# A change to a kernel

A Trainium2 kernel in Tile. Each change is traced through the code before it is run; then its result is given, and at the end why.

## The inputs

From the reference program:

~~~python
kernel_name = 'mk_recurrent_d1_jaxref_r4_e6d03b'
_drawn_inputs = setup_inputs
def setup_inputs(seed: int=0):
    np.random.seed(seed)
    _w = jnp.asarray
    def _L0_attn_setup():
        import jax, jax.numpy as jnp
        import numpy as np
        B, S, D = (8, 512, 256)
        key = jax.random.key(seed)
        k1, k2, k3, k4 = jax.random.split(key, 4)
        x = jax.random.normal(k1, (B, S, D), dtype=jnp.float32)
        W0 = jax.random.normal(k2, (D, D), dtype=jnp.float32) / jnp.sqrt(jnp.float32(D))
        Wkv = jax.random.normal(k3, (2 * D, D), dtype=jnp.float32) / jnp.sqrt(jnp.float32(D))
        bkv = jax.random.normal(k4, (2 * D,), dtype=jnp.float32) * 0.01
        eta = jnp.float32(0.1)
        return {'x': x, 'W0': W0, 'Wkv': Wkv, 'bkv': bkv, 'eta': eta}
    _L0_attn_in = _L0_attn_setup()
    def _L0_ffn_setup():
        import jax, jax.numpy as jnp
        import numpy as np
        HIDDEN = 256
        NUM_EXPERTS = 16
        TOP_K = 6
        EPS = 1e-10
        key = jax.random.key(seed)
        k1, k2, k3, k4 = jax.random.split(key, 4)
        tokens = jax.random.normal(k1, (4, 512, HIDDEN), dtype=jnp.float32)
        bound = 1.0 / np.sqrt(HIDDEN)
        router_w = jax.random.uniform(k2, (NUM_EXPERTS, HIDDEN), jnp.float32, -bound, bound)
        router_b = jax.random.uniform(k3, (NUM_EXPERTS,), jnp.float32, -bound, bound)
        expert_w = jax.random.normal(k4, (NUM_EXPERTS, HIDDEN, HIDDEN), dtype=jnp.float32) / np.sqrt(HIDDEN)
        return {'tokens': tokens, 'router_w': router_w, 'router_b': router_b, 'expert_w': expert_w}
    _L0_ffn_in = _L0_ffn_setup()
    _d = {'L0_attn_x': _L0_attn_in['x'], 'L0_attn_W0': _L0_attn_in['W0'], 'L0_attn_Wkv': _L0_attn_in['Wkv'], 'L0_attn_bkv': _L0_attn_in['bkv'], 'L0_attn_eta': _L0_attn_in['eta'], 'L0_ffn_router_w': _L0_ffn_in['router_w'], 'L0_ffn_router_b': _L0_ffn_in['router_b'], 'L0_ffn_expert_w': _L0_ffn_in['expert_w']}
    _x0 = _d['L0_attn_x']
    _d['L0_attn_x'] = jax.random.normal(jax.random.fold_in(jax.random.key(seed), 1), (8, 1024, 256), dtype=_x0.dtype)
    del _x0
    return _d
def setup_inputs(seed=0):
    import zlib
    import numpy as np
    out = dict(_drawn_inputs(seed))
    spreads = {}
    factors = {'L0_attn_bkv': 200.0}
    for name, (base, spread) in spreads.items():
        noise = np.random.default_rng([zlib.crc32(name.encode()), seed]).standard_normal(out[name].shape)
        drawn = base * np.exp(spread * noise) if base else spread * noise
        out[name] = jnp.asarray(drawn.astype(out[name].dtype))
    for name, factor in factors.items():
        out[name] = (out[name] * factor).astype(out[name].dtype)
    return out
~~~

## The kernel

This version passes the check below.

~~~python
from contextlib import ExitStack, nullcontext
import concourse.bass as bass
import concourse.tile as tile
from concourse import mybir
from concourse.masks import make_identity
from concourse._compat import with_exitstack
F32 = mybir.dt.float32
F32R = mybir.dt.float32r
AF = mybir.ActivationFunctionType
ALU = mybir.AluOpType
AX = mybir.AxisListType
PSUM = bass.MemoryType.PSUM
P = 128
Q = 32
TOP_K = 6
LN_EPS = 1e-5
EPS = 1e-10
ABSENT = -3.0e38
TAKEN = 3.0e38
GROUP = 4
AHEAD = 5
BY_PE = 4
BY_ACT = 8
ON_ACT = (1, 3, 5, 7, 9, 11)
@with_exitstack
def ttt_moe_kernel(
    ctx: ExitStack,
    tc: tile.TileContext,
    x: bass.AP,
    w0: bass.AP,
    wkv: bass.AP,
    bkv: bass.AP,
    eta: bass.AP,
    router_w: bass.AP,
    router_b: bass.AP,
    expert_w: bass.AP,
    out: bass.AP,
):
    nc = tc.nc
    B, S, D = x.shape
    NE = router_w.shape[0]
    KD = D // P
    TS = P // B
    NT = S // TS
    NPAIR = NE // 2
    NVR = D + NE
    NQ = P // Q
    assert D == 2 * P and TS * B == P and NT * TS == S and B == 8 and TS == 16
    const = ctx.enter_context(tc.tile_pool(name="const", bufs=1))
    state = ctx.enter_context(tc.tile_pool(name="state", bufs=2))
    xin = ctx.enter_context(tc.tile_pool(name="xin", bufs=10))
    prep = ctx.enter_context(tc.tile_pool(name="prep", bufs=AHEAD + 1))
    group = ctx.enter_context(tc.tile_pool(name="group", bufs=2))
    work = ctx.enter_context(tc.tile_pool(name="work", bufs=2))
    small = ctx.enter_context(tc.tile_pool(name="small", bufs=4))
    dram = ctx.enter_context(tc.tile_pool(name="dram", bufs=3, space=bass.MemoryType.DRAM))
    ps_misc = ctx.enter_context(tc.tile_pool(name="ps_misc", bufs=2, space=PSUM))
    ps_solve = ctx.enter_context(tc.tile_pool(name="ps_solve", bufs=1, space=PSUM))
    ps_exp = ctx.enter_context(tc.tile_pool(name="ps_exp", bufs=3, space=PSUM))
    ps_rec = ctx.enter_context(tc.tile_pool(name="ps_rec", bufs=1, space=PSUM))
    counts = [1, 1, 2]
    while sum(counts) < NT:
        counts.append(min(GROUP, NT - sum(counts)))
    where = []
    for n, c in enumerate(counts):
        where += [(n, sum(counts[:n]), j) for j in range(c)]
    x_tiles = {}
    def load(i):
        if i % 2 == 0:
            x_tiles[i // 2] = xin.tile([P, KD, D], F32, tag="in", name=f"x_{i // 2}")
        nc.sync.dma_start(
            out=x_tiles[i // 2][:, i % 2, :],
            in_=x[:, i * TS : (i + 1) * TS, :].rearrange("b t d -> t b d"),
        )
    def x_tile(i):
        return x_tiles[i // 2][:, i % 2, :]
    def solving(name):
        return ps_solve.tile([P, 512], F32, tag="solve", name=name)
    def misc(name):
        return ps_misc.tile([P, 512], F32, tag="misc", name=name)
    raws = {}
    def fetch_expert(e):
        raws[e] = xin.tile([P, KD, D], F32, tag="in", name=f"raw_{e}")
        nc.sync.dma_start(out=raws[e], in_=expert_w[e].rearrange("(k p) f -> p k f", p=P))
    load(0)
    r_raw = const.tile([NE, D], F32)
    nc.sync.dma_start(out=r_raw, in_=router_w)
    w_raw = const.tile([P, 2 * KD, D], F32)
    nc.sync.dma_start(out=w_raw[:, KD:, :], in_=wkv[D:, :].rearrange("(c p) d -> p c d", p=P))
    fetch_expert(0)
    fetch_expert(1)
    bias = const.tile([P, NVR], F32)
    nc.sync.dma_start(out=bias[:, D:], in_=router_b.partition_broadcast(P))
    eta_sb = const.tile([P, 1], F32)
    nc.sync.dma_start(out=eta_sb, in_=eta.partition_broadcast(P))
    fetch_expert(2)
    fetch_expert(3)
    nc.sync.dma_start(out=bias[:, :D], in_=bkv[D:].partition_broadcast(P))
    ident = const.tile([P, P], F32)
    make_identity(nc, ident)
    neg_half = const.tile([P, 1], F32)
    nc.gpsimd.memset(neg_half, -0.5)
    def split(hi, lo, src, engine=None):
        nc.scalar.copy(hi, src)
        (engine or nc.vector).tensor_sub(lo, src, hi.bitcast(F32))
    w_vr = [const.tile([P, KD, NVR], F32R, tag=f"w_vr{n}", name=f"w_vr{n}") for n in range(2)]
    def transpose_w():
        for k in range(KD):
            t = misc(f"wtr_{k}")
            for c in range(KD):
                nc.tensor.transpose(
                    t[:, c * P : (c + 1) * P], w_raw[:, KD + c, k * P : (k + 1) * P], ident
                )
            nc.tensor.transpose(t[:, D : D + NE], r_raw[:, k * P : (k + 1) * P], ident[:NE, :NE])
            split(w_vr[0][:, k, :], w_vr[1][:, k, :], t[:, :NVR])
    wt_ps = ps_rec.tile([P, KD * D], F32, tag="wt_ps", name="wt_ps")
    def new_state(i):
        hi = state.tile([P, KD, D], F32R, tag="wt_hi", name=f"wt_hi_{i}")
        lo = state.tile([P, KD, D], F32R, tag="wt_lo", name=f"wt_lo_{i}")
        split(hi.rearrange("p k e -> p (k e)"), lo.rearrange("p k e -> p (k e)"), wt_ps)
        return hi, lo
    def first_state():
        for n in range(2 * KD):
            k, c = n // KD, n % KD
            nc.tensor.matmul(
                wt_ps[:, k * D + c * P : k * D + (c + 1) * P],
                lhsT=w_raw[:, c, k * P : (k + 1) * P], rhs=ident,
                start=(n == 0), stop=True, skip_group_check=True,
            )
        return new_state(0)
    we = [const.tile([P, KD, NE, D], F32R, tag=f"we{n}", name=f"we{n}") for n in range(2)]
    def split_experts(pair):
        for e in (2 * pair, 2 * pair + 1):
            split(we[0][:, :, e, :], we[1][:, :, e, :], raws.pop(e), nc.gpsimd if e % 2 else nc.vector)
    def at(b, size=Q):
        return slice(b * size, (b + 1) * size)
    class Prepared:
        pass
    tiles = {}
    def layernorm(i):
        q = tiles[i] = Prepared()
        xt = x_tile(i)
        st = small.tile([P, nc.vector.BN_STATS_DIM], F32, tag="st", name=f"st_{i}")
        nc.vector.bn_stats(st, xt)
        mv = small.tile([P, nc.vector.BN_AGGR_DIM], F32, tag="mv", name=f"mv_{i}")
        nc.vector.bn_aggr(mv, st)
        ve = small.tile([P, 1], F32, tag="ve", name=f"ve_{i}")
        nc.gpsimd.tensor_scalar_add(ve, mv[:, 1:2], LN_EPS)
        rstd = small.tile([P, 1], F32, tag="rstd", name=f"rstd_{i}")
        nc.gpsimd.tensor_tensor(rstd, ve, neg_half, ALU.pow)
        q.xn = work.tile([P, D], F32, tag="xn", name=f"xn_{i}", bufs=3)
        if i < BY_ACT:
            shift = small.tile([P, 1], F32, tag="shift", name=f"shift_{i}")
            nc.vector.scalar_tensor_tensor(shift, mv[:, 0:1], -1.0, rstd, op0=ALU.mult, op1=ALU.mult)
            nc.scalar.activation(q.xn, xt, AF.Identity, bias=shift, scale=rstd)
        else:
            nc.vector.tensor_scalar(q.xn, xt, mv[:, 0:1], rstd, ALU.subtract, ALU.mult)
        if i < BY_PE:
            return
        q.xT = work.tile([P, KD * P], F32, tag="xT", name=f"xT_{i}", bufs=3)
        xr = work.tile([P, D], F32, tag="xr", name=f"xr_{i}")
        nc.vector.transpose(
            xr.rearrange("p (c k t) -> p k c t", c=NQ, k=KD),
            q.xn.rearrange("p (k c t) -> p k c t", c=NQ, k=KD),
        )
        bounce = dram.tile([NQ, Q, NQ, KD * Q], F32, tag="bounce", name=f"bounce_{i}")
        nc.sync.dma_start(out=bounce.rearrange("b d c f -> (b d) (c f)"), in_=xr)
        for c in range(NQ):
            nc.sync.dma_start(
                out=q.xT[at(c), :].rearrange("p (b f) -> p b f", b=NQ),
                in_=bounce[:, :, c, :].rearrange("b d f -> d b f"),
            )
    def transpose_x(i):
        q = tiles[i]
        q.xT_two = prep.tile([P, KD, 2, P], F32R, tag="xT_two", name=f"xT_two_{i}")
        q.xT_hi, q.xT_lo = q.xT_two[:, :, 0, :], q.xT_two[:, :, 1, :]
        if i < BY_PE:
            t = misc(f"xtr_{i}")
            for k in range(KD):
                nc.tensor.transpose(t[:, k * P : (k + 1) * P], q.xn[:, k * P : (k + 1) * P], ident)
            split(q.xT_hi, q.xT_lo, t[:, : KD * P].rearrange("p (k t) -> p k t", k=KD))
        else:
            hi, lo = (a.rearrange("p k (b t) -> p k b t", b=NQ) for a in (q.xT_hi, q.xT_lo))
            split(hi, lo, q.xT.rearrange("p (b k t) -> p k b t", b=NQ, k=KD))
        q.xn_hi = prep.tile([P, D], F32R, tag="xn_hi", name=f"xn_hi_{i}")
        q.xn_lo = prep.tile([P, D], F32R, tag="xn_lo", name=f"xn_lo_{i}")
        split(q.xn_hi, q.xn_lo, q.xn, nc.gpsimd)
    def accumulate(o, hi, lo, rhs_hi, rhs_lo, first=True, **kw):
        terms = [t for a, b, r in zip(hi, lo, rhs_hi) for t in ((a, r), (b, r))]
        terms += zip(hi, rhs_lo)
        for m, (a, b) in enumerate(terms):
            nc.tensor.matmul(
                o, lhsT=a, rhs=b, start=first and m == 0, stop=(m == len(terms) - 1), **kw
            )
    def project(i, g, j):
        q = tiles[i]
        gram = misc(f"gram_{i}")
        for k in range(KD):
            nc.tensor.matmul(
                gram[:, : 2 * P], lhsT=q.xT_hi[:, k, :],
                rhs=q.xT_two[:, k, :, :].rearrange("p n t -> p (n t)"),
                start=(k == 0), stop=(k == KD - 1), skip_group_check=True,
            )
        q.gram, q.cross = gram, work.tile([P, P], F32R, tag="cross", name=f"cross_{i}")
        nc.scalar.copy(q.cross, gram[:, P : 2 * P])
        vr = misc(f"vr_{i}")
        accumulate(
            vr[:, :NVR],
            [q.xT_hi[:, k, :] for k in range(KD)], [q.xT_lo[:, k, :] for k in range(KD)],
            [w_vr[0][:, k, :] for k in range(KD)], [w_vr[1][:, k, :] for k in range(KD)],
        )
        nc.vector.tensor_add(g.lg[:, j, :NE], vr[:, D:NVR], bias[:, D:])
        q.vr = vr
    def project_end(i, g, j):
        q = tiles[i]
        nc.tensor.matmul(
            q.gram[:, :P], lhsT=q.cross, rhs=ident_r, start=False, stop=True, skip_group_check=True
        )
        xx = work.tile([P, P], F32, tag="xx", name=f"xx_{i}")
        with tc.high_priority() if j == g.count - 1 else nullcontext():
            nc.vector.tensor_add(xx, q.gram[:, :P], q.cross.bitcast(F32))
            nc.vector.tensor_mul(g.a[:, j, :, :], xx.unsqueeze(1).broadcast_to([P, 2, P]), masks)
        q.hv = prep.tile([P, D], F32, tag="hv", name=f"hv_{i}")
        nc.vector.scalar_tensor_tensor(
            q.hv, q.vr[:, :D], -0.5, half_b, op0=ALU.mult, op1=ALU.subtract
        )
    layernorm(0)
    transpose_w()
    ident_r = const.tile([P, P], F32R)
    nc.scalar.copy(ident_r, ident)
    ident_q = const.tile([P, Q], F32)
    for b in range(NQ):
        nc.scalar.copy(ident_q[at(b), :], ident[at(b), at(b)])
    neg_c = const.tile([P, 1], F32)
    nc.vector.tensor_scalar_mul(neg_c, eta_sb, -2.0 / (B * D))
    half_b = const.tile([P, D], F32)
    nc.scalar.mul(half_b, bias[:, :D], 0.5)
    ones = const.tile([P, P], F32)
    nc.gpsimd.memset(ones, 1.0)
    keep = const.tile([P, 2, P], F32)
    nc.gpsimd.affine_select(
        out=keep[:, 0, :], in_=ones, compare_op=ALU.is_ge, fill=0.0, base=-B,
        pattern=[[-B, TS], [0, B]], channel_multiplier=1,
    )
    nc.gpsimd.affine_select(
        out=keep[:, 1, :], in_=ones, compare_op=ALU.is_gt, fill=0.0, base=0,
        pattern=[[B, TS], [0, B]], channel_multiplier=-1,
    )
    masks = const.tile([P, 2, P], F32)
    nc.vector.tensor_scalar_mul(masks, keep, neg_c)
    u_full, t_half = [], []
    for n in range(2):
        u = const.tile([P, GROUP, P], F32, tag=f"u_{n}", name=f"u_{n}")
        nc.gpsimd.memset(u, 0.0)
        u_full.append(u)
        t = const.tile([P, GROUP // 2, P // 2], F32, tag=f"t_{n}", name=f"t_{n}")
        nc.gpsimd.memset(t, 0.0)
        t_half.append(t)
    stores = {}
    def open_group(n, first, count):
        m, j = first // GROUP, first % GROUP
        if j == 0:
            store = stores[m] = Prepared()
            store.a = group.tile([P, GROUP, 2, P], F32, tag="a", name=f"a_{m}")
            store.lg = group.tile([P, GROUP, NE + 2], F32, tag="lg", name=f"lg_{m}")
            nc.gpsimd.memset(store.lg[:, :, NE:], ABSENT)
            store.u, store.t = u_full[m % 2], t_half[m % 2]
            store.u_hi = group.tile([P, GROUP, P], F32R, tag="u_hi", name=f"u_hi_{m}")
            store.u_lo = group.tile([P, GROUP, P], F32R, tag="u_lo", name=f"u_lo_{m}")
            for name in ("q1", "q2", "uq", "tq", "z"):
                setattr(store, name, group.tile([P, GROUP, Q], F32, tag=name, name=f"{name}_{m}", bufs=1))
            store.z2 = group.tile([P, GROUP // 2, P // 2], F32, tag="z2", name=f"z2_{m}", bufs=1)
        g = Prepared()
        g.n, g.first, g.count = n, first, count
        for name, t in vars(stores[m]).items():
            if name in ("t", "z2"):
                setattr(g, name, t)
            else:
                setattr(g, name, t[:, j : j + count])
        g.halves = []
        for odd in range(2):
            js = [n for n in range(count) if (j + n) % 2 == odd]
            if js:
                g.halves.append((odd, slice(js[0], js[-1] + 1, 2), slice((j + js[0]) // 2, (j + js[-1]) // 2 + 1)))
        g.half_of = [((j + n) % 2, (j + n) // 2) for n in range(count)]
        return g
    def gates(g):
        n, c = g.n, g.count
        def wide(name, w=NE, bufs=2):
            return group.tile([P, GROUP, w], F32, tag=name, name=f"{name}_{n}", bufs=bufs)[:, :c, :]
        def narrow(name):
            return group.tile([P, GROUP], F32, tag=name, name=f"{name}_{n}", bufs=4)[:, :c]
        lg, top, d, ex = g.lg, wide("top", 8), wide("d"), wide("ex")
        marked, chosen, gate = wide("marked", NE + 2), wide("chosen"), wide("gate", bufs=4)
        for j in range(c):
            nc.vector.max(top[:, j, :], lg[:, j, :NE])
        nc.vector.tensor_sub(d, lg[:, :, :NE], top[:, :, 0:1].broadcast_to([P, c, NE]))
        nc.vector.memset(top[:, :, TOP_K:], ABSENT)
        nc.scalar.activation(ex, d, AF.Exp)
        for j in range(c):
            nc.vector.match_replace(
                marked[:, j, :], in_to_replace=top[:, j, :], in_values=lg[:, j, :], imm_value=TAKEN
            )
        s_all, s_top, den, r_den = narrow("s_all"), narrow("s_top"), narrow("den"), narrow("r_den")
        total, acc, eps_sum = narrow("total"), narrow("acc"), narrow("eps_sum")
        nc.vector.tensor_reduce(s_all, ex, AX.X, ALU.add)
        nc.vector.scalar_tensor_tensor(
            chosen, marked[:, :, :NE], TAKEN, ex, op0=ALU.is_equal, op1=ALU.mult
        )
        nc.vector.tensor_reduce(s_top, chosen, AX.X, ALU.add)
        nc.vector.scalar_tensor_tensor(den, s_all, EPS, s_top, op0=ALU.mult, op1=ALU.add)
        nc.vector.reciprocal(r_den, den)
        nc.vector.tensor_mul(total, s_top, r_den)
        nc.vector.scalar_tensor_tensor(acc, total, EPS, den, op0=ALU.max, op1=ALU.mult)
        nc.vector.reciprocal(acc, acc)
        nc.vector.tensor_mul(gate, chosen, acc.unsqueeze(2).broadcast_to([P, c, NE]))
        nc.vector.tensor_scalar_mul(eps_sum, total, EPS)
        for j in range(c):
            q = tiles[g.first + j]
            q.gate, q.eps_sum = gate[:, j, :], eps_sum[:, j : j + 1]
            q.u_hi, q.u_lo = g.u_hi[:, j, :], g.u_lo[:, j, :]
    def step_q(g, name, rhs, out):
        c = g.count
        ps = solving(f"{name}_ps_{g.n}")
        for j in range(c):
            for b in range(P // Q):
                nc.tensor.matmul(
                    ps[at(b), j * Q : (j + 1) * Q], lhsT=g.a[at(b), j, 0, at(b)],
                    rhs=rhs[at(b), j, :], start=True, stop=True, skip_group_check=True,
                )
        nc.vector.tensor_add(
            out, ps[:, : c * Q].rearrange("p (j q) -> p j q", q=Q),
            ident_q.unsqueeze(1).broadcast_to([P, c, Q]),
        )
    def solve_0(g):
        c = g.count
        for b in range(P // Q):
            nc.vector.tensor_add(
                g.q1[at(b)], g.a[at(b), :, 1, at(b)],
                ident_q[at(b), :].unsqueeze(1).broadcast_to([Q, c, Q]),
            )
    def solve_1(g):
        step_q(g, "q2", g.q1, g.q2)
    def solve_2(g):
        c = g.count
        step_q(g, "uq", g.q2, g.uq)
        nc.vector.transpose(
            g.tq.rearrange("p j q -> p (j q)"), g.uq.rearrange("p j q -> p (j q)")
        )
        for b in range(P // Q):
            nc.scalar.copy(g.u[at(b), :, at(b)], g.uq[at(b)])
        for odd, js, ms in g.halves:
            for b in range(2):
                nc.scalar.copy(g.t[at(2 * odd + b), ms, at(b)], g.tq[at(b), js])
    def solve_3(g):
        c = g.count
        ps = solving(f"z_ps_{g.n}")
        for j in range(c):
            o = slice(j * Q, (j + 1) * Q)
            for a, b in ((0, 1), (2, 3)):
                nc.tensor.matmul(
                    ps[at(a), o], lhsT=g.a[at(b), j, 0, at(a)], rhs=g.uq[at(b), j, :],
                    start=True, stop=True, skip_group_check=True,
                )
            nc.tensor.matmul(
                ps[at(1), o], lhsT=g.a[at(0), j, 1, at(1)], rhs=g.tq[at(0), j, :],
                start=True, stop=True, skip_group_check=True,
            )
        nc.scalar.copy(
            g.z[: 3 * Q].rearrange("p j q -> p (j q)"), ps[: 3 * Q, : c * Q]
        )
    def solve_4(g):
        c = g.count
        ps = solving(f"y_ps_{g.n}")
        for j in range(c):
            o = slice(j * Q, (j + 1) * Q)
            for b, lhs in ((0, g.tq), (2, g.tq), (1, g.uq)):
                nc.tensor.matmul(
                    ps[at(b), o], lhsT=lhs[at(b), j, :], rhs=g.z[at(b), j, :],
                    start=True, stop=True, skip_group_check=True,
                )
        y = ps[:, : c * Q].rearrange("p (j q) -> p j q", q=Q)
        for b in (0, 2):
            nc.scalar.copy(g.u[at(b), :, at(b + 1)], y[at(b)])
        for odd, js, ms in g.halves:
            nc.scalar.copy(g.t[at(2 * odd + 1), ms, at(0)], y[at(1), js])
    H = P // 2
    def solve_5(g):
        ps = solving(f"z2_ps_{g.n}").rearrange("p (m h) -> p m h", h=H)
        for j, (odd, m) in enumerate(g.half_of):
            nc.tensor.matmul(
                ps[at(odd, H), m, :], lhsT=g.a[H:, j, 0, :H], rhs=g.u[H:, j, H:],
                start=True, stop=True, skip_group_check=True,
            )
        for odd, js, ms in [(None, None, slice(0, g.count // 2))] if g.count == GROUP else g.halves:
            rows = slice(0, P) if odd is None else at(odd, H)
            nc.scalar.copy(g.z2[rows, ms, :], ps[rows, ms, :])
    def solve_6(g):
        ps = solving(f"y2_ps_{g.n}").rearrange("p (m h) -> p m h", h=H)
        for odd, m in g.half_of:
            nc.tensor.matmul(
                ps[at(odd, H), m, :], lhsT=g.t[at(odd, H), m, :], rhs=g.z2[at(odd, H), m, :],
                start=True, stop=True, skip_group_check=True,
            )
        for odd, js, ms in g.halves:
            nc.scalar.copy(g.u[:H, js, H:], ps[at(odd, H), ms, :])
        split(g.u_hi, g.u_lo, g.u)
    solve = [solve_1, solve_2, solve_3, solve_4, solve_5, solve_6]
    def errors_1(i):
        q = tiles[i]
        q.pe = ps_rec.tile([P, 2 * D], F32, tag="pe", name=f"pe_{i}")
        hi, lo = wt
        accumulate(
            q.pe[:, :D],
            [q.xT_hi[:, k, :] for k in range(KD)], [q.xT_lo[:, k, :] for k in range(KD)],
            [hi[:, k, :] for k in range(KD)], [lo[:, k, :] for k in range(KD)],
        )
        q.p = work.tile([P, D], F32, tag="p", name=f"p_{i}")
        nc.vector.scalar_tensor_tensor(
            q.p, q.hv, 2.0, q.pe[:, :D], op0=ALU.mult, op1=ALU.add
        )
        q.p_hi = work.tile([P, D], F32R, tag="p_hi", name=f"p_hi_{i}")
        q.p_lo = work.tile([P, D], F32R, tag="p_lo", name=f"p_lo_{i}")
        split(q.p_hi, q.p_lo, q.p)
    def errors_2(i):
        q = tiles[i]
        e = q.pe[:, D:]
        accumulate(e, [q.u_hi], [q.u_lo], [q.p_hi], [q.p_lo])
        q.step_hi = work.tile([P, D], F32R, tag="step_hi", name=f"step_hi_{i}")
        nc.scalar.mul(q.step_hi, e, neg_c)
        q.step_lo = work.tile([P, D], F32R, tag="step_lo", name=f"step_lo_{i}")
        nc.vector.scalar_tensor_tensor(
            q.step_lo, e, neg_c, q.step_hi.bitcast(F32), op0=ALU.mult, op1=ALU.subtract
        )
        q.hy = work.tile([P, D], F32, tag="hy", name=f"hy_{i}")
        nc.vector.scalar_tensor_tensor(q.hy, e, 0.5, q.hv, op0=ALU.mult, op1=ALU.subtract)
    def update(i):
        nonlocal wt
        q = tiles[i]
        for k in range(KD):
            kk = slice(k * P, (k + 1) * P)
            accumulate(
                wt_ps[:, k * D : (k + 1) * D],
                [q.xn_hi[:, kk]], [q.xn_lo[:, kk]], [q.step_hi], [q.step_lo],
                first=False, skip_group_check=True,
            )
        wt = new_state(i + 1)
    def experts(i, pair):
        q = tiles[i]
        if pair == 0:
            q.mix = [None, None]
        h = ps_exp.tile([P, 2 * D], F32, tag="h", name=f"h_{i}_{pair}")
        two = slice(2 * pair, 2 * pair + 2)
        rhs = [
            [w[:, k, two, :].rearrange("p e f -> p (e f)") for k in range(KD)] for w in we
        ]
        accumulate(
            h, [q.xT_hi[:, k, :] for k in range(KD)], [q.xT_lo[:, k, :] for k in range(KD)], *rhs
        )
        for j in range(2):
            e = 2 * pair + j
            he, gate = h[:, j * D : (j + 1) * D], q.gate[:, e : e + 1]
            if e in ON_ACT:
                part = work.tile([P, D], F32, tag="part", name=f"part_{i}_{e}", bufs=3)
                nc.scalar.mul(part, he, gate)
                if q.mix[1] is not None:
                    new = work.tile([P, D], F32, tag="mix_1", name=f"mix_{i}_{e}", bufs=3)
                    nc.gpsimd.tensor_add(new, q.mix[1], part)
                    part = new
                q.mix[1] = part
            else:
                new = work.tile([P, D], F32, tag=f"mix_{j}", name=f"mix_{i}_{e}", bufs=3)
                if q.mix[j] is None:
                    nc.vector.tensor_scalar(new, he, gate, q.eps_sum, ALU.mult, ALU.add)
                else:
                    nc.vector.scalar_tensor_tensor(
                        new, he, gate, q.mix[j], op0=ALU.mult, op1=ALU.add
                    )
                q.mix[j] = new
    def finish(i):
        q = tiles[i]
        xt = x_tile(i)
        m = work.tile([P, D], F32, tag="m", name=f"m_{i}")
        nc.vector.tensor_add(m, q.mix[0], q.mix[1])
        th = work.tile([P, D], F32, tag="th", name=f"th_{i}")
        nc.scalar.activation(th, m, AF.Tanh, scale=0.5)
        my = work.tile([P, D], F32, tag="my", name=f"my_{i}")
        nc.gpsimd.tensor_mul(my, m, q.hy)
        o = work.tile([P, D], F32, tag="o", name=f"o_{i}")
        nc.vector.scalar_tensor_tensor(o, th, 1.0, my, op0=ALU.add, op1=ALU.mult)
        (nc.vector if i == NT - 1 else nc.gpsimd).tensor_add(o, o, xt)
        nc.sync.dma_start(
            out=out[:, i * TS : (i + 1) * TS, :].rearrange("b t d -> t b d"), in_=o
        )
    opened = {}
    def project_x(i):
        n, first, j = where[i]
        if n not in opened:
            opened[n] = open_group(n, first, counts[n])
        project(i, opened[n], j)
        if j == counts[n] - 1:
            with tc.high_priority() if n < 2 else nullcontext():
                gates(opened[n])
    def project_y(i):
        n, first, j = where[i]
        project_end(i, opened[n], j)
        if j == counts[n] - 1:
            with tc.high_priority():
                solve_0(opened[n])
    def solve_x(n, m):
        solve[m](opened[n])
    events = {}
    def put(slot, pair, what, *args):
        events.setdefault((slot, pair), []).append((what, args))
    chain = {
        0: (3, 9, 10), 1: (13, 16, 18), 2: (21, 23, 25), 3: (27, 29, 31), 4: (33, 38, 40),
        5: (42, 45, 47), 6: (49, 51, 55),
    }
    for i in range(NT):
        late = 1 if i % GROUP == GROUP - 2 else 0
        spots = chain.get(i, (8 * i, 8 * i + 3, 8 * i + 5 + late))
        for what, spot in zip((errors_1, errors_2, update), spots):
            if what is not update or i + 1 < NT:
                put(spot // 8, spot % 8, what, i)
        if i + 1 < NT:
            put(i + 1, 1, finish, i)
    solves = {
        0: (1, 2, 3, 4, 5, 6), 1: (9, 10, 12, 13, 13, 14), 2: (15, 17, 18, 19, 20, 21),
        3: (30, 31, 33, 34, 35, 36),
    }
    for n, c in enumerate(counts):
        f = 8 * sum(counts[:n])
        spots = solves.get(n, (f - 10, f - 8, f - 6, f - 4, f - 2, f))
        for m, spot in enumerate(spots):
            put(spot // 8, spot % 8, solve_x, n, m)
    preps = {1: 6, 2: 10, 3: 12, 4: 17, 5: 19, 6: 25, 7: 27, 8: 33, 9: 35}
    for i in range(1, NT):
        spot = preps.get(i, 8 * (i - AHEAD) + 1)
        norm, turn = {1: (1, 4), 2: (7, 9), 3: (8, 8)}.get(i, (spot - 10, spot - 1))
        fetch = max(4, spot - 21)
        if i >= BY_PE:
            put(fetch // 8, fetch % 8, load, i)
        put(norm // 8, norm % 8, layernorm, i)
        put(turn // 8, turn % 8, transpose_x, i)
        put(spot // 8, spot % 8, project_x, i)
        put((spot + 1) // 8, (spot + 1) % 8, project_y, i)
    ctx.enter_context(tc.manual_schedule(engines={mybir.EngineType.PE, mybir.EngineType.SP}))
    transpose_x(0)
    split_experts(0)
    load(1)
    for e in range(4, NE):
        fetch_expert(e)
        if e == 5:
            nc.sync.dma_start(out=w_raw[:, :KD, :], in_=w0.rearrange("(c p) d -> p c d", p=P))
        if e in (9, 11):
            load(2 if e == 9 else 3)
    project_x(0)
    project_y(0)
    for i in range(NT):
        for pair in range(NPAIR):
            if i == 0 and pair == 1:
                wt = first_state()
            for what, args in events.get((i, pair), []):
                what(*args)
            if i == 0 and pair + 1 < NPAIR:
                split_experts(pair + 1)
            experts(i, pair)
    finish(NT - 1)
_INS = [
    "L0_attn_x", "L0_attn_W0", "L0_attn_Wkv", "L0_attn_bkv", "L0_attn_eta",
    "L0_ffn_router_w", "L0_ffn_router_b", "L0_ffn_expert_w",
]
def kernel(**inputs):
    import numpy as _np
    import concourse.bacc as _bacc
    import concourse.tile as _tile
    from concourse import mybir as _mybir
    from concourse.bass_utils import run_bass_kernel_spmd as _run
    nc = _bacc.Bacc("TRN2", target_bir_lowering=False, num_devices=1)
    arrays, args = {}, []
    for name in _INS:
        a = _np.ascontiguousarray(_np.atleast_1d(_np.asarray(inputs[name])))
        arrays[f"in_{name}_dram"] = a
        args.append(
            nc.dram_tensor(f"in_{name}_dram", a.shape, _mybir.dt.from_np(a.dtype), kind="ExternalInput").ap()
        )
    shape = tuple(inputs["L0_attn_x"].shape)
    args.append(nc.dram_tensor("out_0_dram", shape, _mybir.dt.float32, kind="ExternalOutput").ap())
    with _tile.TileContext(nc, schedule_with_timeline_sim=True) as tc:
        ttt_moe_kernel(tc, *args)
    r = _run(nc, [arrays], core_ids=[0])
    return r.results[0]["out_0_dram"]
~~~

## The check

Each version is built for the chip and then run in the instruction-level simulator with its race detector on. The run must end, and the outputs must be finite and agree with the reference within bounds. A version can fail by a data race, a semaphore race, a deadlock, NaN or inf, wrong values, a read of memory that it has not written, or a refusal by the build. The simulator fills memory that was never written with NaN and refuses most reads of bytes that still belong to an earlier tile. Tile gives a tile its slot at its first write; tiles of one tag take their slots in the order in which the code first writes them, while other ready work may be reordered; a deadlock over slots is found when the kernel is built. The race detector takes semaphore waits and drains, with what follows from them, as order. Queue order serves between TensorE's matmuls and transposes, except in the row-tile case below; on another engine it does not order a compute instruction's write after an earlier compute instruction's read, whatever the distance. It also counts as data races, when nothing orders them, two engines on one PSUM bank and 32-partition quadrant, reads included; two matmuls from different row tiles of one tiling mode into one bank and quadrant; and two Pool instructions in which different Q7 cores both read or both write the same 16 partitions, the cores being counted from each operand's start partition. A wait on an engine's compute instruction covers its earlier compute instructions. Most reads of SBUF or PSUM bytes last written under another tensor's name are refused, padding included.

## Change 1, to the kernel above

~~~diff
--- before.py
+++ after.py
@@ -21,6 +21,7 @@
 AHEAD = 5
 BY_PE = 4
 BY_ACT = 8
+BY_PE_GRAM = 8
 ON_ACT = (1, 3, 5, 7, 9, 11)
 @with_exitstack
 def ttt_moe_kernel(
@@ -201,8 +202,20 @@
                 rhs=q.xT_two[:, k, :, :].rearrange("p n t -> p (n t)"),
                 start=(k == 0), stop=(k == KD - 1), skip_group_check=True,
             )
-        q.gram, q.cross = gram, work.tile([P, P], F32R, tag="cross", name=f"cross_{i}")
+        q.gram = gram
+        q.cross = work.tile([P, P], F32R, tag="cross", name=f"cross_{i}")
         nc.scalar.copy(q.cross, gram[:, P : 2 * P])
+        if i >= BY_PE_GRAM:
+            turned = work.tile([P, P], F32, tag="turned", name=f"turned_{i}")
+            nc.vector.transpose(turned, q.cross.bitcast(F32))
+            q.cross_t = work.tile([P, P], F32, tag="cross_t", name=f"cross_t_{i}")
+            for c in range(NQ):
+                nc.sync.dma_start(
+                    out=q.cross_t[at(c), :].rearrange("p (b f) -> p b f", b=NQ),
+                    in_=turned[:, at(c)].rearrange("(b d) f -> d b f", b=NQ),
+                )
+            q.xx = work.tile([P, P], F32, tag="xx", name=f"xx_{i}")
+            nc.vector.tensor_add(q.xx, gram[:, :P], q.cross.bitcast(F32))
         vr = misc(f"vr_{i}")
         accumulate(
             vr[:, :NVR],
@@ -213,12 +226,17 @@
         q.vr = vr
     def project_end(i, g, j):
         q = tiles[i]
-        nc.tensor.matmul(
-            q.gram[:, :P], lhsT=q.cross, rhs=ident_r, start=False, stop=True, skip_group_check=True
-        )
-        xx = work.tile([P, P], F32, tag="xx", name=f"xx_{i}")
+        if i < BY_PE_GRAM:
+            nc.tensor.matmul(
+                q.gram[:, :P], lhsT=q.cross, rhs=ident_r, start=False, stop=True, skip_group_check=True
+            )
         with tc.high_priority() if j == g.count - 1 else nullcontext():
-            nc.vector.tensor_add(xx, q.gram[:, :P], q.cross.bitcast(F32))
+            if i < BY_PE_GRAM:
+                xx = work.tile([P, P], F32, tag="xx", name=f"xx_{i}")
+                nc.vector.tensor_add(xx, q.gram[:, :P], q.cross.bitcast(F32))
+            else:
+                xx = work.tile([P, P], F32, tag="xx2", name=f"xx2_{i}")
+                nc.gpsimd.tensor_add(xx, q.xx, q.cross_t)
             nc.vector.tensor_mul(g.a[:, j, :, :], xx.unsqueeze(1).broadcast_to([P, 2, P]), masks)
         q.hv = prep.tile([P, D], F32, tag="hv", name=f"hv_{i}")
         nc.vector.scalar_tensor_tensor(
~~~

### Trace

1. Diff in order.
 - Constant `BY_PE_GRAM = 8`.
 - `project`: `q.gram` and `q.cross` are set on separate lines. For i >= 8, new work tiles `turned` [128,128] F32 and `cross_t` [128,128] F32, a Vector transpose, four SP DMAs from SBUF to SBUF, and `q.xx` (tag `xx`), a Vector add that reads gram's bank.
 - `project_end`: the closing matmul and the PSUM add remain for i < 8. For i >= 8 a Pool add writes new tag `xx2` from `q.xx` and `q.cross_t`.

2. Algebra. Is the replacement equal to the old sum? The old path added transposed cross into `gram[:, :P]` by `rhs=ident_r`, then added cross. The Vector transpose works on 32x32 blocks, so turned[32b+d, 32c+f] = cross[32b+f, 32c+d]. The wanted cross_t[32c+d, 32b+f] is cross[32b+f, 32c+d], which is turned[32b+d, 32c+f]. The DMA names `turned[:, at(c)].rearrange("(b d) f -> d b f", b=NQ)`: the same element, read as a flat index. For c=0, b=1, d=2, f=3 it names turned[34,3] and writes cross_t[2,35]; for c=3, b=3, d=31, f=31, turned[127,127] to cross_t[127,127]. As intended arithmetic this closes.

3. Does the machine reach those partitions? The source pattern has dim 0 = d (step one partition, count 32), dim 1 = b (step 32 partitions, count 4), dim 2 = f. The Trainium skill's DMA page, in its rules for kernel authors, says an SBUF-side pattern whose non-leading dim steps whole partitions mis-addresses: the partition comes from dim 0 only, and later steps run inside that partition's row. A `turned` row is 512 bytes, so b=1 reads 16384 bytes further along partition d, b=2 at 32768, b=3 at 49152. These bytes are outside `turned`. The older x path avoids this: its SBUF side is the plain `xr`, and the blocking `bounce[:, :, c, :].rearrange("b d f -> d b f")` is on DRAM. This stays open as a fault in addressing, met when tile 8 runs, if the program builds.

4. Destination and writers. `q.cross_t[at(c), :].rearrange("p (b f) -> p b f", b=NQ)` splits only the free axis: legal. Four DMAs write quadrants c=0..3, covering all 128 rows and columns before the Pool read. `q.cross.bitcast(F32)` reads what ACT wrote. The Pool add has SBUF operands only, so it is legal for Pool. No unwritten byte arises from the named extents.

5. PSUM. With the closing matmul absent for i >= 8, is the first group complete? Its last matmul is the one at k=1, the one with `stop=(k == KD - 1)` true. The ACT read of columns 128..255 and the Vector read of columns 0..127 share a bank; the add also needs `q.cross`, the output of that ACT copy, so it follows it. No PSUM conflict there. `misc` has two slots: gram(i), vr(i). Gram's last reader moves earlier, into `project`, and `vr` is read until `q.hv` in `project_end`. This closes.

6. SP order. Could SP block PE in a cycle? At tile 8, `preps` gives slot 33: project in slot 4, pair 1, and project_end in pair 2. The four DMAs wait on `turned`, which waits on ACT cross, which waits on gram matmuls already ahead in PE order. Those need xT of tile 8, whose bounce DMAs were put at spot 23, earlier on SP. A middle trip, i=20, has spot 121, norm 111; last, i=63, spot 465, norm 455. Earlier DMAs always come first; no cycle appears. Tags `turned`, `cross_t` and `xx2` have two slots, each released within its own trip.

7. Space. Three new work tags, two slots of 512 bytes each: 3072 bytes per partition. Is that near the limit? Sum in bytes, slots padded to 32.
 - const: r_raw 1024, w_raw 4096, bias 1088, ident 512, w_vr 4352, we 65536, ident_r 512, ident_q 128, half_b 1024, ones 512, keep 1024, masks 1024, u 4096, t 1024, three [P,1] tiles 96. Total 86048.
 - state: 2 tags x 2 x 2048 = 8192. Running 94240.
 - xin: 10 x 2048 = 20480. Running 114720.
 - prep: (2048+1024+1024+1024) x 6 = 30720. Running 145440.
 - group: a 8192, lg 576, u_hi and u_lo 8192, five Q tiles 2560, z2 512, gate tiles 256+1536+576+1024 = 3392, seven narrow tags 7x4x32 = 896. Total 24320. Running 169760.
 - work before: xn 3072, xT 3072, xr 2048, cross 1024, xx 1024, p/p_hi/p_lo/step_hi/step_lo/hy 12288, part 3072, mix_0 and mix_1 6144, m/th/my/o 8192. Total 39936. Running 209696.
 - small: five tags x 4 x 32 = 640. Running 210336.

8. Against the limit: the skill's SBUF page gives 224 KiB active less 16 KiB scratch, about 208 KiB, or 212992 bytes. The passing kernel at 210336 fits with 2656 to spare. Adding 3072 gives 213408, which exceeds it by 416. Does padding decide it? Without padding the narrow, small and [P,1] tiles shrink by about 996 bytes, and 212412 would fit; the stated 32-byte padding keeps 213408. Any other reserved constant only raises the total.

9. Weighing. Two faults stand. The space sum exceeds the limit by a narrow 416 bytes, and would be met at build on every schedule. If the allocation does fit, the source pattern of step 3 either is refused as an operand or reads other tiles' bytes 16 KiB and more past `turned`. The build comes first, so a refusal is the likeliest forecast, with a refused read of foreign bytes second.

Verdict before the run: the build refuses it (chance of passing: 8 in 100).

### Result

The version was refused by the build.

~~~text
ValueError: Not enough space for pool "small" with 0.625 kb per partition, max_allocated=0 in MemoryType.SB. There was 0.0625 kb per partition left
  Pool allocated at kernel.py:56
  line 608, in kernel: ttt_moe_kernel(tc, *args)
~~~

## Trying a fix

Steps 7 and 8 found it: pool "small" needs 0.625 kb, 640 bytes, 0.0625 kb, 64, remained. So 576 must go; dropping `xx2` frees 1024. Step 3's `turned` source also needs mending: blocks move in DRAM, as in `layernorm`.

~~~diff
--- before.py
+++ after.py
@@ -210,8 +210,10 @@
             nc.vector.transpose(turned, q.cross.bitcast(F32))
             q.cross_t = work.tile([P, P], F32, tag="cross_t", name=f"cross_t_{i}")
+            bounce = dram.tile([NQ, Q, NQ, Q], F32, tag="bounce_c", name=f"bounce_c_{i}")
+            nc.sync.dma_start(out=bounce.rearrange("b d c f -> (b d) (c f)"), in_=turned)
             for c in range(NQ):
                 nc.sync.dma_start(
                     out=q.cross_t[at(c), :].rearrange("p (b f) -> p b f", b=NQ),
-                    in_=turned[:, at(c)].rearrange("(b d) f -> d b f", b=NQ),
+                    in_=bounce[:, :, c, :].rearrange("b d f -> d b f"),
                 )
             q.xx = work.tile([P, P], F32, tag="xx", name=f"xx_{i}")
@@ -236,6 +238,6 @@
                 nc.vector.tensor_add(xx, q.gram[:, :P], q.cross.bitcast(F32))
             else:
-                xx = work.tile([P, P], F32, tag="xx2", name=f"xx2_{i}")
-                nc.gpsimd.tensor_add(xx, q.xx, q.cross_t)
+                xx = q.xx
+                nc.gpsimd.tensor_add(xx, xx, q.cross_t)
             nc.vector.tensor_mul(g.a[:, j, :, :], xx.unsqueeze(1).broadcast_to([P, 2, P]), masks)
         q.hv = prep.tile([P, D], F32, tag="hv", name=f"hv_{i}")
~~~

Two slots of 512 bytes go, so "small" should fit with 448 bytes over. Pool adds in place, element by element, as the last add of `o` does. Every SBUF side of the DMAs now takes its partitions from dim 0, and Tile orders the DRAM write before the reads. The new risk is SP waiting on tile i's gram in its fixed order; PE's needed loads precede it, so a deadlock looks unlikely. Chance of passing: 85 in 100.

The patched version passed the check.

The run confirms that the patched version builds and that its outputs agree, though it was not run on a chip. It cures the shortage. It gives up the separate `xx2` tile, so an `xx` slot is held until the mask product, and the direct SBUF to SBUF transfer, which becomes one DRAM write and four reads. The DRAM hunk was not tested alone, so the run does not prove that the old source pattern failed.

## Why change 1 failed

The rule is the builder's: the SBUF pools that are open together must fit in one partition, each tag counted in padded bytes times its slots. The lines behind the shortage are the three new `work` tags; `small` is unchanged and meets it because it is the SBUF pool opened after `work`.

Before the change the pools fitted: 212832 bytes were available, and the kernel's 210336 left 2496, less than the 3072 added. The SBUF page's figure is approximate, and here it is 160 bytes higher than what the builder gave.

On a chip. The build refuses this version, so no program exists and nothing reaches a chip.

The trace in hindsight. The forecast of a build refusal was right. Steps 7 and 8 decided it, and the tile sums of step 7 recount exactly.

Step 8 is false in "exceeds it by 416" and in "2656 to spare": the refusal implies 576 over and 2496 spare. Step 9 repeats "416 bytes". The assumed limit, 212992, was 160 bytes too high; the printed lines do not show where those go.

Neither run settles step 3's source pattern: the first stopped at the build, and the patched version no longer has it. The DMA page supports that fault, since `turned[:, at(c)].rearrange("(b d) f -> d b f", b=NQ)` steps 32 partitions in its second dim. The patched version stores plain `turned` into the DRAM tile `bounce` and does the blocking there.

To carry over. When a change adds tags, slots or larger tiles while SBUF is nearly full, add up all SBUF pools that are open together in padded bytes times `bufs`, and expect that the refusal may name a later pool that did not grow. Keep a margin, since the space the builder gave here was 160 bytes below the SBUF page's approximate figure.
